# A change to a kernel

A Trainium2 kernel in raw Bass. Each change is traced through the code before it is run; then its result is given, and at the end why.

## The inputs

From the reference program:

~~~python
kernel_name = 'mk_gnn_preln_d1_gnn_r8_57709c'
_drawn_inputs = setup_inputs
def setup_inputs(seed: int=0):
    np.random.seed(seed)
    _w = jnp.asarray
    def _rec_inputs():
        import jax
        import jax.numpy as jnp
        _gk = jax.random.key(seed)
        x = -0.0003713 + 1 * jax.random.normal(jax.random.fold_in(_gk, 1), (12500, 128), jnp.float32)
        src = jax.random.randint(jax.random.fold_in(_gk, 2), (200000,), 0, 12500, jnp.int32)
        dst = jax.random.randint(jax.random.fold_in(_gk, 3), (200000,), 0, 12500, jnp.int32)
        _o = jnp.argsort(dst, stable=True)
        src = src[_o]
        dst = dst[_o]
        return (x, src, dst)
    x, src, dst = _rec_inputs()
    def _L0_gnn_setup():
        import jax, jax.numpy as jnp
        import numpy as np
        N, E, D, H = (12500, 75000, 128, 512)
        key = jax.random.key(seed)
        ks = jax.random.split(key, 9)
        s = 0.05
        return {'z': jax.random.normal(ks[0], (N, D), dtype=jnp.float32), 'edge_index': jax.random.randint(ks[1], (2, E), 0, N, dtype=jnp.int64), 'Wg': jax.random.normal(ks[2], (D, D), dtype=jnp.float32) * s, 'Ws': jax.random.normal(ks[3], (D, D), dtype=jnp.float32) * s, 'bg': jnp.zeros((D,), dtype=jnp.float32), 'W1': jax.random.normal(ks[4], (D, H), dtype=jnp.float32) * s, 'b1': jnp.zeros((H,), dtype=jnp.float32), 'W2': jax.random.normal(ks[5], (H, H), dtype=jnp.float32) * s, 'b2': jnp.zeros((H,), dtype=jnp.float32), 'W3': jax.random.normal(ks[6], (H, D), dtype=jnp.float32) * s, 'b3': jnp.zeros((D,), dtype=jnp.float32)}
    _L0_gnn_all = _L0_gnn_setup()
    _L0_gnn_in = {k: v for k, v in _L0_gnn_all.items() if k in ('Wg', 'Ws', 'bg', 'W1', 'b1', 'W2', 'b2', 'W3', 'b3')}
    del _L0_gnn_all
    return {'x': x, 'src': src, 'dst': dst, 'L0_gnn_Wg': _L0_gnn_in['Wg'], 'L0_gnn_Ws': _L0_gnn_in['Ws'], 'L0_gnn_bg': _L0_gnn_in['bg'], 'L0_gnn_W1': _L0_gnn_in['W1'], 'L0_gnn_b1': _L0_gnn_in['b1'], 'L0_gnn_W2': _L0_gnn_in['W2'], 'L0_gnn_b2': _L0_gnn_in['b2'], 'L0_gnn_W3': _L0_gnn_in['W3'], 'L0_gnn_b3': _L0_gnn_in['b3']}
def setup_inputs(seed=0):
    import zlib
    import numpy as np
    out = dict(_drawn_inputs(seed))
    spreads = {'L0_gnn_bg': (0.0, 0.1),
     'L0_gnn_b1': (0.0, 0.1),
     'L0_gnn_b2': (0.0, 0.1),
     'L0_gnn_b3': (0.0, 0.1)}
    factors = {}
    for name, (base, spread) in spreads.items():
        noise = np.random.default_rng([zlib.crc32(name.encode()), seed]).standard_normal(out[name].shape)
        drawn = base * np.exp(spread * noise) if base else spread * noise
        out[name] = jnp.asarray(drawn.astype(out[name].dtype))
    for name, factor in factors.items():
        out[name] = (out[name] * factor).astype(out[name].dtype)
    return out
~~~

## The kernel

This version passes the check below. Parts that the changes do not touch are left out, as marked.

~~~python
from contextlib import ExitStack
import numpy as np
import concourse.bass as bass
from concourse import mybir
ALU = mybir.AluOpType
ACT = mybir.ActivationFunctionType
AX = mybir.AxisListType
F32 = mybir.dt.float32
F16 = mybir.dt.float16
I32 = mybir.dt.int32
P = 128
ROWS = 16
GT = 8
GPI = 4
AHEAD = 2
RAWG = 6
BLK = 256
SPAN = 1024
SCALE = 1024.0
EPS = 1e-5
def at(eng, sem, value):
    if not isinstance(value, int) or value > 0:
        eng.wait_ge(sem, value)
def wait_alone(eng, sem, value, passed):
    eng.wait_ge(sem, value)
    eng.sem_inc(passed)
def gnn_program(nc, x, src, dst, Wg, Ws, bg, W1, b1, W2, b2, W3, b3, out):
    N, D = x.shape
    E = src.shape[0]
    H = W1.shape[1]
    HC = H // P
    NT = BLK // P
    TILES = -(-E // P)
    GROUPS = -(-TILES // GT)
    TURNS = -(-(GROUPS + AHEAD) // GPI)
    BLOCKS = -(-N // BLK)
    CHUNK = P * ROWS
    CHUNKS = N // CHUNK
    REST = N - CHUNKS * CHUNK
    RP, RR = REST // 2, 2
    TC = CHUNKS + 1
    IC = -(-TILES // P)
    FULLQ = (E // P) - (IC - 1) * P
    ODD = E % P
    TB = -(-IC // 4)
    RAWT = RAWG * GT
    assert D == P and TURNS == BLOCKS + 1 and REST and REST % 2 == 0 and ODD and TILES > RAWT + GPI * GT
    assert IC * P >= (GROUPS + 1) * GT
    assert RAWG == 2 * GPI - AHEAD and AHEAD % 2 == 0 and REST <= 2 * P and CHUNKS >= 3
    def tiles_in(g):
        return min(GT, TILES - g * GT) if isinstance(g, int) else GT
    def group(u, r):
        g = GPI * u + r - AHEAD
        return None if isinstance(g, int) and not 0 <= g < GROUPS else g
    with ExitStack() as ctx:
        def sb(name, shape, dt):
            return ctx.enter_context(nc.sbuf_tensor(name, shape, dt))
        def sem(name):
            return ctx.enter_context(nc.semaphore(name))
        table = nc.dram_tensor("h_table", (N, 2 * D), F16, kind="Internal").ap()
        wg = sb("wg", [P, D], F32)
        ws = sb("ws", [P, D], F32)
        w1 = sb("w1", [P, H], F32)
        w2 = sb("w2", [P, HC, H], F32)
        w3 = sb("w3", [P, HC, D], F32)
        bgc = sb("bgc", [P, 1], F32)
        b1c = sb("b1c", [P, HC], F32)
        b2c = sb("b2c", [P, HC], F32)
        b3r = sb("b3r", [1, D], F32)
# ... lines 70 to 92 left out
        verdict = sb("verdict", [1, 1], F32)
        general = sb("general", [1, 1], I32)
        xin = sb("xin", [P, CHUNKS * ROWS + RR, D], F32)
        raw = sb("raw", [P, RAWG, GT, D], F32)
        hval = sb("hval", [P, 2, ROWS, D], F32)
        pair = sb("pair", [P, 2, ROWS, 2 * D], F16)
        stats = sb("stats", [P, 2, ROWS, 6], F32)
        moments = sb("moments", [P, 2, ROWS, 2], F32)
        sdev = sb("sdev", [P, 2, ROWS], F32)
        scale = sb("scale", [P, 2, ROWS], F32)
        shift = sb("shift", [P, 2, ROWS], F32)
        onehot = sb("onehot", [P, 2, GT, P], F16)
        sums = sb("sums", [P, 2, SPAN], F32)
        tblk = sb("tblk", [P, NT, 2 * D], F16)
        xblk = sb("xblk", [P, NT, D], F32)
        h2T = dense[:, 0:HC * BLK].rearrange("p (c n) -> p c n", c=HC)
        h3T = dense[:, HC * BLK:2 * HC * BLK].rearrange("p (c n) -> p c n", c=HC)
        hownT, count, share, meanT, h1T = (dense[:, (2 * HC + k) * BLK:(2 * HC + k + 1) * BLK] for k in range(5))
        oblk = dense[:, (2 * HC + 5) * BLK:].rearrange("p (t d) -> p t d", t=NT)
        banks = ctx.enter_context(nc.psum_tensor("banks", [P, 8, 512], F32))
        seg_ps = [banks[:, b, 0:2 * P].rearrange("p (k w) -> p k w", k=2) for b in range(2)]
        own_ps = banks[:, 2, 0:BLK]
        out_ps = banks[:, 2, BLK:2 * BLK].rearrange("p (t d) -> p t d", t=NT)
        l1_ps = banks[:, 3, 0:BLK]
        l2_ps = [banks[:, 4 + c // 2, (c % 2) * BLK:(c % 2 + 1) * BLK] for c in range(HC)]
        l3_ps = [banks[:, 6 + c // 2, (c % 2) * BLK:(c % 2 + 1) * BLK] for c in range(HC)]
# ... lines 119 to 123 left out
        weights_in = sem("weights_in")
# ... lines 125 to 152 left out
        scale_done = sem("scale_done")
        shift_ready = sem("shift_ready")
        scaled = sem("scaled")
        high_ready = sem("high_ready")
        pair_ready = sem("pair_ready")
        table_in = [sem(f"table_in{s}") for s in range(2)]
        sums_clear = sem("sums_clear")
# ... lines 160 to 162 left out
        gathered = [sem(f"gathered{s}") for s in range(GPI)]
        onehot_ready = sem("onehot_ready")
        seg_done = sem("seg_done")
        added = sem("added")
        moved = sem("moved")
        xblk_in = sem("xblk_in")
        tblk_in = sem("tblk_in")
        own_turned = sem("own_turned")
        hownT_ready = sem("hownT_ready")
        count_ready = sem("count_ready")
        share_ready = sem("share_ready")
        mean_ready = sem("mean_ready")
        l1_done = sem("l1_done")
        h1_ready = sem("h1_ready")
# ... lines 177 to 181 left out
        oblk_ready = sem("oblk_ready")
        out_in = sem("out_in")
# ... lines 184 to 189 left out
        t_chunk = table[0:CHUNKS * CHUNK, :].rearrange("(c p r) d -> c p r d", p=P, r=ROWS)
        x_rest = x[CHUNKS * CHUNK:N, :].rearrange("(p r) d -> p r d", r=RR)
        t_rest = table[CHUNKS * CHUNK:N, :].rearrange("(p r) d -> p r d", r=RR)
        def chunk_rows(c):
            if c < CHUNKS:
                return P, ROWS, xin[:, c * ROWS:(c + 1) * ROWS]
            if c == CHUNKS:
                return RP, RR, xin[:, CHUNKS * ROWS:CHUNKS * ROWS + RR]
            return P, GT, raw[:, c - TC]
        def table_whole(eng):
            for s in range(2):
                eng.wait_ge(table_in[s], 16 * ((TC + 1 - s) // 2))
        def over_turns(eng, step):
            for u in range(3):
                step(u, u - 2 if u >= 2 else None)
            with eng.Fori(3, TURNS - 1) as u:
                step(u, u - 2)
            step(TURNS - 1, TURNS - 3)
        def over_blocks(eng, step):
            step(0, 0)
            with eng.Fori(1, BLOCKS - 1) as m:
                step(m, m)
            step(BLOCKS - 1, BLOCKS - 1)
        def again_over_blocks(eng, step):
            with eng.Fori(0, BLOCKS - 1) as m:
                step(m, m + BLOCKS)
            step(BLOCKS - 1, 2 * BLOCKS - 1)
        def over_all_tiles(eng, m, step):
            step(0, m * TILES + 1)
            with eng.Fori(1, TILES - 1) as t:
                step(t, m * TILES + t + 1)
            step(TILES - 1, (m + 1) * TILES)
        def is_general(eng):
            eng.wait_ge(general_ready, 1)
            return eng.value_load(general[0:1, 0:1], min_val=0, max_val=1) > 0
        def block_rows(m):
            if isinstance(m, int) and m == BLOCKS - 1:
                left = N - m * BLK
                return [(t, min(P, left - t * P)) for t in range(NT) if left > t * P]
            return None
        block = ctx.enter_context(nc.Block())
        @block.sync
        def _(sp):
            sp.dma_start(raw_idx[:], src[0:RAWT * P].rearrange("(g p j) -> p g j", p=P, j=GT)
                         ).then_inc(raw_idx_in, 16)
            for c in range(CHUNKS):
                sp.dma_start(xin[:, c * ROWS:(c + 1) * ROWS], x_chunk[c]).then_inc(x_in[c], 16)
            sp.dma_start(xin[0:RP, CHUNKS * ROWS:CHUNKS * ROWS + RR], x_rest).then_inc(x_in[CHUNKS], 16)
            for c in range(TC):
                s = c % 2
                p, rows, _held = chunk_rows(c)
                sp.wait_ge(pair_ready, c + 1)
                sp.dma_start(t_chunk[c] if c < CHUNKS else t_rest, pair[0:p, s, 0:rows]).then_inc(table_in[s], 16)
            def dense_io(m, k):
                parts = block_rows(m) or [(0, BLK)]
                inc = 16 * NT // len(parts)
                def rows(dram, t, n):
                    if n == BLK:
                        return dram[bass.ds(m * BLK, BLK), :].rearrange("(t p) d -> p t d", t=NT)
                    return dram[m * BLK + t * P:m * BLK + t * P + n, :]
                def held(buf, t, n):
                    return buf[:] if n == BLK else buf[0:n, t]
                at(sp, oblk_ready, k)
                for t, n in parts:
                    sp.dma_start(held(tblk, t, n), rows(table, t, n)).then_inc(tblk_in, inc)
                for t, n in parts:
                    sp.dma_start(held(xblk, t, n), rows(x, t, n)).then_inc(xblk_in, inc)
                sp.wait_ge(oblk_ready, k + 1)
                for t, n in parts:
                    sp.dma_start(rows(out, t, n), held(oblk, t, n)).then_inc(out_in, inc)
            table_whole(sp)
            over_blocks(sp, dense_io)
            again = is_general(sp)
            sp.wait_ge(out_in, 16 * NT * BLOCKS)
            with sp.If(again):
                again_over_blocks(sp, dense_io)
                sp.wait_ge(out_in, 2 * 16 * NT * BLOCKS)
        @block.gpsimd
        def _(pool):
            nc.gpsimd.memset(ident[:], 0.0).then_inc(ident_zero, 1)
            pool.wait_ge(ident_zero, 1)
            nc.gpsimd.affine_select(out=ident[:], in_=ident[:], compare_op=ALU.not_equal, fill=1.0, base=0,
                                    pattern=[[-1, P]], channel_multiplier=1).then_inc(ident_ready, 1)
            nc.gpsimd.iota(iota[:], pattern=[[1, BLK]], base=0, channel_multiplier=0,
                           allow_small_or_imprecise_dtypes=True).then_inc(iota_ready, 1)
            pool.wait_ge(ident_ready, 1)
            nc.gpsimd.tensor_copy(ident16[:], ident[:]).then_inc(ident_ready, 1)
            nc.gpsimd.iota(origin[:], pattern=[[BLK, TURNS], [0, GPI]], base=-BLK, channel_multiplier=0,
                           allow_small_or_imprecise_dtypes=True).then_inc(iota_ready, 1)
            pool.wait_ge(raw_idx_in, 16)
            for g in range(RAWG):
                for j in range(GT):
                    nc.gpsimd.indirect_dma_start(
                        out=raw[:, g, j, :], out_offset=None, in_=x,
                        in_offset=bass.IndirectOffsetOnAxis(ap=raw_idx[:, g, j:j + 1], axis=0),
                    ).then_inc(raw_in[g], 16)
            table_whole(pool)
            pool.wait_ge(turned, 2 * TB)
            def gather_step(u, m):
                for r in range(GPI):
                    g = group(u, r)
                    if g is None or isinstance(g, int) and g < RAWG:
                        continue
                    wait_alone(pool, idx_ready, g - RAWG + 1, issuing)
                    for j in range(tiles_in(g)):
                        nc.gpsimd.indirect_dma_start(
                            out=msgs[:, r, j, :], out_offset=None, in_=table,
                            in_offset=bass.IndirectOffsetOnAxis(ap=idx_slot[:, r, j:j + 1], axis=0),
                        ).then_inc(gathered[r], 16)
            over_turns(pool, gather_step)
            with pool.If(is_general(pool)):
                def gather_tile(t, n):
                    wait_alone(pool, gen_idx_ready, n, issuing)
                    nc.gpsimd.indirect_dma_start(
                        out=msgs[:, 0, 0, :], out_offset=None, in_=table,
                        in_offset=bass.IndirectOffsetOnAxis(ap=idx_slot[:, 0, 0:1], axis=0),
                    ).then_inc(gen_gathered, 16)
                with pool.Fori(0, BLOCKS) as m:
                    over_all_tiles(pool, m, gather_tile)
        @block.tensor
        def _(pe):
# ... lines 311 to 323 left out
            def segment(u, r):
                g = group(u, r)
                if g is None:
                    return
                b = r % 2
                n = tiles_in(g)
                if isinstance(g, int) and g < RAWG:
                    rows = pair[:, (TC + g) % 2]
                    arrived, count_in = pair_ready, TC + g + 1
                else:
                    rows = msgs[:, r]
                    arrived, count_in = gathered[r], 16 * GT * (u - 2) + 16 * n
                at(pe, added, g - 1)
                pe.wait_ge(onehot_ready, g + 1)
                pe.wait_ge(arrived, count_in)
                for j in range(n):
                    for half in range(2):
                        nc.tensor.matmul(seg_ps[b][:, 0], rows[:, j, half * D:(half + 1) * D],
                                         onehot[:, b, j, :], start=(j == 0 and half == 0),
                                         stop=(j == n - 1 and half == 1))
                for j in range(n):
                    mm = nc.tensor.matmul(seg_ps[b][:, 1], ones16[:], onehot[:, b, j, :],
                                          start=(j == 0), stop=(j == n - 1))
                mm.then_inc(seg_done, 1)
            def turn_own(k):
                pe.wait_ge(tblk_in, 16 * NT * (k + 1))
                at(pe, hownT_ready, k)
                for t in range(NT):
                    for half in range(2):
                        mm = nc.tensor.matmul(own_ps[:, t * P:(t + 1) * P], tblk[:, t, half * D:(half + 1) * D],
                                              ident16[:], start=(half == 0), stop=(half == 1))
                mm.then_inc(own_turned, 1)
            def layer1(k):
                pe.wait_ge(hownT_ready, k + 1)
                nc.tensor.matmul(l1_ps, ws[:], hownT[:], start=True, stop=False)
                pe.wait_ge(mean_ready, k + 1)
                nc.tensor.matmul(l1_ps, wg[:], meanT[:], start=False, stop=True).then_inc(l1_done, 1)
            def layer2(k):
                pe.wait_ge(h1_ready, k + 1)
                for c in range(HC):
                    mm = nc.tensor.matmul(l2_ps[c], w1[:, c * P:(c + 1) * P], h1T[:], start=True, stop=True)
                    if c % 2:
                        mm.then_inc(l2_done, 1)
            def layer3(k):
                pe.wait_ge(h2_ready, HC * (k + 1))
                for c in range(HC):
                    for q in range(HC):
                        mm = nc.tensor.matmul(l3_ps[c], w2[:, q, c * P:(c + 1) * P], h2T[:, q],
                                              start=(q == 0), stop=(q == HC - 1))
                    if c % 2:
                        mm.then_inc(l3_done, 1)
            def layer4(k):
                at(pe, oblk_ready, k)
                for t in range(NT):
                    nc.tensor.matmul(out_ps[:, t], ones32[:], b3r[:], start=True, stop=False)
                    if t == 0:
                        pe.wait_ge(h3_ready, HC * (k + 1))
                    for q in range(HC):
                        mm = nc.tensor.matmul(out_ps[:, t], h3T[:, q, t * P:(t + 1) * P], w3[:, q],
                                              start=False, stop=(q == HC - 1))
                mm.then_inc(l4_done, 1)
# ... lines 385 to 401 left out
                layer3(k)
                layer4(k)
            def step(u, m):
                segment(u, 0)
                if m is not None:
                    turn_own(m)
                segment(u, 1)
                if m is not None:
                    layer1(m)
                segment(u, 2)
                if m is not None:
                    layer2(m)
                segment(u, 3)
                if m is not None:
                    layer3(m)
                    layer4(m)
                if isinstance(u, int) and u == 1:
                    pe.wait_ge(weights_in, 16 * 9)
                    pe.wait_ge(worst_ready, 1)
                    nc.tensor.matmul(excess_ps, worst[:], ident[:], start=True, stop=True
                                     ).then_inc(excess_turned, 1)
                    pe.wait_ge(general_ready, 1)
            pe.wait_ge(dst_turned, TB)
            pe.wait_ge(ident_ready, 2)
            over_turns(pe, step)
            dense_block(BLOCKS - 1, BLOCKS - 1)
# ... lines 428 to 434 left out
        def _(act):
            act.dma_start(raw_dst[:], dst[0:RAWT * P].rearrange("(g p j) -> p g j", p=P, j=GT)
                          ).then_inc(raw_dst_in, 16)
            for k, (a, s) in enumerate(((src, src_in), (dst, dst_in))):
                act.dma_start(stage[:, k, 0:IC - 1, :],
                              a[0:(IC - 1) * P * P].rearrange("(c q e) -> q c e", q=P, e=P)).then_inc(s, 16)
                act.wait_ge(stage_padded, k + 1)
                act.dma_start(stage[0:FULLQ, k, IC - 1, :],
                              a[(IC - 1) * P * P:E - ODD].rearrange("(q e) -> q e", e=P)).then_inc(s, 16)
                act.dma_start(stage[FULLQ:FULLQ + 1, k, IC - 1, 0:ODD],
                              a[E - ODD:E].rearrange("(q e) -> q e", q=1)).then_inc(s, 16)
            def load_weights():
                for to, frm in ((wg[:], Wg), (ws[:], Ws), (w1[:], W1),
                                (w2[:], W2.rearrange("(k p) n -> p k n", p=P)),
                                (w3[:], W3.rearrange("(k p) n -> p k n", p=P)),
                                (bgc[:], bg.rearrange("(p o) -> p o", o=1)),
                                (b1c[:], b1.rearrange("(c p) -> p c", p=P)),
                                (b2c[:], b2.rearrange("(c p) -> p c", p=P)),
                                (b3r[:], b3.rearrange("(o d) -> o d", o=1))):
                    act.dma_start(to, frm, allow_slow_non_contiguous=frm is not W1).then_inc(weights_in, 16)
            def norm_sdev(c):
                s = c % 2
                p, rows, _held = chunk_rows(c)
                act.wait_ge(moments_done, c + 1)
                nc.scalar.activation(sdev[0:p, s, 0:rows], moments[0:p, s, 0:rows, 1], ACT.Sqrt,
                                     bias=eps[0:p, 0:1], scale=1 / SCALE ** 2).then_inc(sdev_ready, 1)
            def norm_scale(c):
                s = c % 2
                p, rows, held = chunk_rows(c)
                at(act, pair_ready, c - 1)
                act.wait_ge(shift_ready, c + 1)
                for r in range(rows):
                    ins = nc.scalar.activation(hval[0:p, s, r], held[0:p, r], ACT.Relu,
                                               bias=shift[0:p, s, r:r + 1], scale=scale[0:p, s, r:r + 1])
                ins.then_inc(scaled, 1)
                act.wait_ge(scaled, c + 1)
                if c - 2 >= TC:
                    act.wait_ge(seg_done, c - 2 - TC + 1)
                elif c >= 2:
                    act.wait_ge(table_in[s], 16 * (c // 2))
                nc.scalar.copy(pair[0:p, s, 0:rows, 0:D], hval[0:p, s, 0:rows]).then_inc(high_ready, 1)
            def cast_stage():
                for k, s in enumerate((src_in, dst_in)):
                    act.wait_ge(s, 48)
                    nc.scalar.copy(stagef[:, k], stage[:, k]).then_inc(stage_cast, 1)
            def take_dst():
                for q in range(TB):
                    n = min(4, IC - 4 * q)
                    act.wait_ge(turned, TB + q + 1)
                    nc.scalar.copy(dst_all[:, 4 * q * P:(4 * q + n) * P], turn_ps[TB + q][:, 0:n * P]
                                   ).then_inc(dst_turned, 1)
# ... lines 486 to 488 left out
            def take_base():
                act.wait_ge(base_spread, 1)
                nc.scalar.copy(base_all[:], base_ps).then_inc(base_ready, 1)
            act.wait_ge(consts_ready, 1)
            norm_sdev(0)
            for c in range(TC + RAWG):
                if c + 1 < TC + RAWG:
                    norm_sdev(c + 1)
                norm_scale(c)
                if c == 0:
                    load_weights()
                if c == 1:
                    cast_stage()
                if c == TC - 3:
                    take_dst()
                if c == TC - 2:
                    take_base()
            act.wait_ge(weights_in, 16 * 9)
            def dense_block(m, k):
                act.wait_ge(own_turned, k + 1)
                nc.scalar.mul(hownT[:], own_ps, 1 / SCALE).then_inc(hownT_ready, 1)
                act.wait_ge(l1_done, k + 1)
# ... lines 511 to 525 left out
        def _(dve):
            nc.vector.memset(stage[:, 0, IC - 1, :], 0).then_inc(stage_padded, 1)
            nc.vector.memset(stage[:, 1, IC - 1, :], N).then_inc(stage_padded, 1)
            nc.vector.memset(eps[:], EPS / SCALE ** 2)
            nc.vector.memset(ones32[:], 1.0)
            nc.vector.memset(ones16[:], 1.0).then_inc(consts_ready, 1)
            def norm_stats(c):
                s = c % 2
                p, rows, held = chunk_rows(c)
                if c < TC:
                    dve.wait_ge(x_in[c], 16)
                else:
                    dve.wait_ge(raw_in[c - TC], 16 * GT)
                for r in range(rows):
                    ins = nc.vector.bn_stats(stats[0:p, s, r], held[0:p, r])
                ins.then_inc(stats_done, 1)
                dve.wait_ge(stats_done, c + 1)
                for r in range(rows):
                    ins = nc.vector.bn_aggr(moments[0:p, s, r], stats[0:p, s, r])
                ins.then_inc(moments_done, 1)
            def norm_shift(c):
                s = c % 2
                p, rows, _held = chunk_rows(c)
                dve.wait_ge(sdev_ready, c + 1)
                nc.vector.reciprocal(scale[0:p, s, 0:rows], sdev[0:p, s, 0:rows]).then_inc(scale_done, 1)
                dve.wait_ge(scale_done, c + 1)
                nc.vector.scalar_tensor_tensor(out=shift[0:p, s, 0:rows], in0=moments[0:p, s, 0:rows, 0],
                                               scalar=-1.0, in1=scale[0:p, s, 0:rows],
                                               op0=ALU.mult, op1=ALU.mult).then_inc(shift_ready, 1)
            def norm_low(c):
                s = c % 2
                p, rows, _held = chunk_rows(c)
                dve.wait_ge(high_ready, c + 1)
                nc.vector.tensor_tensor(pair[0:p, s, 0:rows, D:2 * D], hval[0:p, s, 0:rows],
                                        pair[0:p, s, 0:rows, 0:D], ALU.subtract).then_inc(pair_ready, 1)
            def take_idx():
                for q in range(TB):
                    lo = 4 * q * P
                    hi = min(lo + 4 * P, IC * P)
                    dve.wait_ge(turned, q + 1)
                    nc.vector.tensor_copy(idx_all[:, lo:hi], turn_ps[q][:, 0:hi - lo]).then_inc(idx_turned, 1)
                dve.wait_ge(idx_turned, TB)
                dve.wait_ge(raw_idx_in, 16)
                nc.vector.tensor_copy(idx_all[:, 0:RAWT], raw_idx[:].rearrange("p g j -> p (g j)"))
                for g in range(RAWG, RAWG + GPI):
                    nc.vector.tensor_copy(idx_slot[:, (g + AHEAD) % GPI], idx_all[:, g * GT:(g + 1) * GT]
                                          ).then_inc(idx_ready, 1)
            def take_rel():
                dve.wait_ge(base_ready, 1)
                dve.wait_ge(iota_ready, 2)
                nc.vector.tensor_tensor(rel_all[:].rearrange("p (g j) -> p g j", j=GT),
                                        dst_all[:, 0:GROUPS * GT].rearrange("p (g j) -> p g j", j=GT),
                                        base_all[:].unsqueeze(2).to_broadcast([P, GROUPS, GT]),
                                        ALU.subtract).then_inc(rel_ready, 1)
                nc.vector.tensor_tensor(offset[:], base_all[:], origin[:, AHEAD:AHEAD + GROUPS],
                                        ALU.subtract).then_inc(rel_ready, 1)
                dve.wait_ge(rel_ready, 2)
                nc.vector.tensor_scalar(offset_row[:], offset[0:1, :], 0.0, float(SPAN - P), ALU.max, ALU.min
                                        ).then_inc(offset_ready, 1)
                dve.wait_ge(offset_ready, 1)
# ... lines 586 to 599 left out
            def settle():
                dve.wait_ge(excess_turned, 1)
                nc.vector.tensor_reduce(verdict[:], excess_ps, AX.X, ALU.max).then_inc(verdict_ready, 1)
                dve.wait_ge(verdict_ready, 1)
                nc.vector.tensor_scalar(general[:], verdict[:], 0.0, None, ALU.is_gt).then_inc(general_ready, 1)
            def make_onehot(g, b):
                nc.vector.tensor_tensor(onehot[:, b], iota[:, 0:P].unsqueeze(1).to_broadcast([P, GT, P]),
                                        rel_all[:, bass.ds(g * GT, GT)].unsqueeze(2).to_broadcast([P, GT, P]),
                                        ALU.is_equal).then_inc(onehot_ready, 1)
            def add_sums(g, b):
                first = dve.value_load(offset_row[0:1, bass.ds(g, 1)], min_val=0, max_val=SPAN - P)
                at(dve, added, g)
                dve.wait_ge(seg_done, g + 1)
                window = sums[:, :, bass.ds(first, P)]
                nc.vector.tensor_tensor(window, seg_ps[b], window, ALU.add).then_inc(added, 1)
            def fill_idx(g, r):
                nc.vector.tensor_copy(idx_slot[:, r], idx_all[:, bass.ds(g * GT, GT)]).then_inc(idx_ready, 1)
            def move_on(u):
                if not isinstance(u, int) or u > 1:
                    dve.wait_ge(mean_ready, u - 1)
                parts = SPAN // BLK
                for c in range(parts - 1):
                    nc.vector.tensor_copy(sums[:, :, c * BLK:(c + 1) * BLK], sums[:, :, (c + 1) * BLK:(c + 2) * BLK]
                                          ).then_inc(moved, 1)
                    dve.wait_ge(moved, parts * (u - 1) + c + 1)
                nc.vector.memset(sums[:, :, (parts - 1) * BLK:], 0.0).then_inc(moved, 1)
                wait_alone(dve, moved, parts * u, dve_passed)
            def mean(k, total, number):
                nc.vector.tensor_scalar(count[:], number, 1.0, SCALE, ALU.max, ALU.mult).then_inc(count_ready, 1)
                dve.wait_ge(count_ready, k + 1)
                nc.vector.reciprocal(share[:], count[:]).then_inc(share_ready, 1)
                dve.wait_ge(share_ready, k + 1)
                nc.vector.tensor_tensor(meanT[:], total, share[:], ALU.mult).then_inc(mean_ready, 1)
            def residual(k):
                dve.wait_ge(xblk_in, 16 * NT * (k + 1))
                dve.wait_ge(l4_done, k + 1)
                at(dve, out_in, 16 * NT * k)
                nc.vector.tensor_tensor(oblk[:], out_ps, xblk[:], ALU.add).then_inc(oblk_ready, 1)
            def step(u, m):
                for r in range(GPI):
                    g = group(u, r)
                    if g is None:
                        continue
                    static = isinstance(g, int)
                    if not static or g > 0:
                        add_sums(g - 1, (r - 1) % 2)
                    if static and g == 0:
                        make_onehot(0, 0)
                    if not static or g + 1 < GROUPS:
                        make_onehot(g + 1, (r + 1) % 2)
                    if not static or RAWG < g and g + GPI - 1 < GROUPS:
                        fill_idx(g + GPI - 1, (r + GPI - 1) % GPI)
                    if static and g + 1 < RAWG:
                        if g + 3 < RAWG:
                            norm_stats(TC + g + 3)
                        if g + 2 < RAWG:
                            norm_shift(TC + g + 2)
                        norm_low(TC + g + 1)
                    if r == 0:
                        dve.wait_ge(added, g)
                        if m is not None:
                            mean(m, sums[:, 0, 0:BLK], sums[:, 1, 0:BLK])
                        move_on(u)
                if isinstance(u, int) and u == 1:
                    settle()
                if m is not None:
                    residual(m)
            norm_stats(0)
            for c in range(TC):
                norm_stats(c + 1)
# ... lines 670 to 674 left out
            norm_stats(TC + 1)
            norm_shift(TC)
            norm_low(TC - 1)
            nc.vector.memset(sums[:], 0.0).then_inc(sums_clear, 1)
            take_rel()
            norm_stats(TC + 2)
            norm_shift(TC + 1)
            norm_low(TC)
            dve.wait_ge(sums_clear, 1)
            judge()
            over_turns(dve, step)
            add_sums(GROUPS - 1, (GROUPS - 1) % 2)
            dve.wait_ge(added, GROUPS)
            mean(BLOCKS - 1, sums[:, 0, 0:BLK], sums[:, 1, 0:BLK])
            residual(BLOCKS - 1)
            with dve.If(is_general(dve)):
                def spread_tile(t, n):
                    nc.vector.tensor_copy(idx_slot[:, 0, 0:1], idx_all[:, bass.ds(t, 1)]).then_inc(gen_idx_ready, 1)
                    nc.vector.tensor_scalar(onehot[:, 0, 0:NT, :].rearrange("p t w -> p (t w)"), iota[:],
                                            dst_all[:, bass.ds(t, 1)], None, ALU.is_equal
                                            ).then_inc(gen_onehot, 1)
                    wait_alone(dve, gen_seg, n, dve_passed)
# ... lines 697 to 705 left out
_INS = ['x', 'src', 'dst', 'L0_gnn_Wg', 'L0_gnn_Ws', 'L0_gnn_bg', 'L0_gnn_W1', 'L0_gnn_b1',
        'L0_gnn_W2', 'L0_gnn_b2', 'L0_gnn_W3', 'L0_gnn_b3']
def kernel(**inputs):
# ... lines 709 to 712 left out
    for name in _INS:
        a = np.ascontiguousarray(inputs[name])
        arrays[f"in_{name}_dram"] = a
        args.append(nc.dram_tensor(f"in_{name}_dram", a.shape, mybir.dt.from_np(a.dtype), kind="ExternalInput").ap())
    args.append(nc.dram_tensor("out_0_dram", tuple(inputs['x'].shape), F32, kind="ExternalOutput").ap())
# ... lines 718 to 721 left out
~~~

## The check

Each version is built for the chip and then run in the instruction-level simulator with its race detector on. The run must end, and the outputs must be finite and agree with the reference within bounds. A version can fail by a data race, a semaphore race, a deadlock, NaN or inf, wrong values, a read of memory that it has not written, or a refusal by the build. The simulator fills memory that was never written with NaN and refuses most reads of bytes that still belong to an earlier tile.

## Change 1, to the kernel above

~~~diff
--- before.py
+++ after.py
@@ -10,10 +10,12 @@
 I32 = mybir.dt.int32
 P = 128
 ROWS = 16
+DVE_ROWS = 3
 GT = 8
 GPI = 4
 AHEAD = 2
-RAWG = 6
+RAWG = 10
+OWN = 4
 BLK = 256
 SPAN = 1024
 SCALE = 1024.0
@@ -46,7 +48,7 @@
     RAWT = RAWG * GT
     assert D == P and TURNS == BLOCKS + 1 and REST and REST % 2 == 0 and ODD and TILES > RAWT + GPI * GT
     assert IC * P >= (GROUPS + 1) * GT
-    assert RAWG == 2 * GPI - AHEAD and AHEAD % 2 == 0 and REST <= 2 * P and CHUNKS >= 3
+    assert RAWG == 3 * GPI - AHEAD and AHEAD % 2 == 0 and REST <= 2 * P and CHUNKS >= 3
     def tiles_in(g):
         return min(GT, TILES - g * GT) if isinstance(g, int) else GT
     def group(u, r):
@@ -93,7 +95,7 @@
         verdict = sb("verdict", [1, 1], F32)
         general = sb("general", [1, 1], I32)
         xin = sb("xin", [P, CHUNKS * ROWS + RR, D], F32)
-        raw = sb("raw", [P, RAWG, GT, D], F32)
+        raw = sb("raw", [P, OWN, GT, D], F32)
         hval = sb("hval", [P, 2, ROWS, D], F32)
         pair = sb("pair", [P, 2, ROWS, 2 * D], F16)
         stats = sb("stats", [P, 2, ROWS, 6], F32)
@@ -105,14 +107,16 @@
         sums = sb("sums", [P, 2, SPAN], F32)
         tblk = sb("tblk", [P, NT, 2 * D], F16)
         xblk = sb("xblk", [P, NT, D], F32)
+        tlast = pair[:, 0, 0:NT]
+        xlast = hval[:, 0, 0:NT]
         h2T = dense[:, 0:HC * BLK].rearrange("p (c n) -> p c n", c=HC)
         h3T = dense[:, HC * BLK:2 * HC * BLK].rearrange("p (c n) -> p c n", c=HC)
         hownT, count, share, meanT, h1T = (dense[:, (2 * HC + k) * BLK:(2 * HC + k + 1) * BLK] for k in range(5))
         oblk = dense[:, (2 * HC + 5) * BLK:].rearrange("p (t d) -> p t d", t=NT)
         banks = ctx.enter_context(nc.psum_tensor("banks", [P, 8, 512], F32))
         seg_ps = [banks[:, b, 0:2 * P].rearrange("p (k w) -> p k w", k=2) for b in range(2)]
-        own_ps = banks[:, 2, 0:BLK]
-        out_ps = banks[:, 2, BLK:2 * BLK].rearrange("p (t d) -> p t d", t=NT)
+        own_ps = banks[:, 3, BLK:2 * BLK]
+        out_ps = banks[:, 2, 0:BLK].rearrange("p (t d) -> p t d", t=NT)
         l1_ps = banks[:, 3, 0:BLK]
         l2_ps = [banks[:, 4 + c // 2, (c % 2) * BLK:(c % 2 + 1) * BLK] for c in range(HC)]
         l3_ps = [banks[:, 6 + c // 2, (c % 2) * BLK:(c % 2 + 1) * BLK] for c in range(HC)]
@@ -153,6 +157,7 @@
         scale_done = sem("scale_done")
         shift_ready = sem("shift_ready")
         scaled = sem("scaled")
+        dve_scaled = sem("dve_scaled")
         high_ready = sem("high_ready")
         pair_ready = sem("pair_ready")
         table_in = [sem(f"table_in{s}") for s in range(2)]
@@ -167,6 +172,8 @@
         moved = sem("moved")
         xblk_in = sem("xblk_in")
         tblk_in = sem("tblk_in")
+        xlast_in = sem("xlast_in")
+        tlast_in = sem("tlast_in")
         own_turned = sem("own_turned")
         hownT_ready = sem("hownT_ready")
         count_ready = sem("count_ready")
@@ -190,12 +197,16 @@
         t_chunk = table[0:CHUNKS * CHUNK, :].rearrange("(c p r) d -> c p r d", p=P, r=ROWS)
         x_rest = x[CHUNKS * CHUNK:N, :].rearrange("(p r) d -> p r d", r=RR)
         t_rest = table[CHUNKS * CHUNK:N, :].rearrange("(p r) d -> p r d", r=RR)
+        def raw_rows(g):
+            return raw[:, g] if g < OWN else xin[:, (g - OWN) * GT:(g - OWN + 1) * GT]
         def chunk_rows(c):
             if c < CHUNKS:
                 return P, ROWS, xin[:, c * ROWS:(c + 1) * ROWS]
             if c == CHUNKS:
                 return RP, RR, xin[:, CHUNKS * ROWS:CHUNKS * ROWS + RR]
-            return P, GT, raw[:, c - TC]
+            return P, GT, raw_rows(c - TC)
+        def dve_rows(c):
+            return max(1, DVE_ROWS * chunk_rows(c)[1] // ROWS)
         def table_whole(eng):
             for s in range(2):
                 eng.wait_ge(table_in[s], 16 * ((TC + 1 - s) // 2))
@@ -227,6 +238,8 @@
                 left = N - m * BLK
                 return [(t, min(P, left - t * P)) for t in range(NT) if left > t * P]
             return None
+        def is_last(k):
+            return isinstance(k, int) and k == BLOCKS - 1
         block = ctx.enter_context(nc.Block())
         @block.sync
         def _(sp):
@@ -235,33 +248,55 @@
             for c in range(CHUNKS):
                 sp.dma_start(xin[:, c * ROWS:(c + 1) * ROWS], x_chunk[c]).then_inc(x_in[c], 16)
             sp.dma_start(xin[0:RP, CHUNKS * ROWS:CHUNKS * ROWS + RR], x_rest).then_inc(x_in[CHUNKS], 16)
+            for to, frm in ((wg[:], Wg), (ws[:], Ws), (w1[:], W1),
+                            (w2[:], W2.rearrange("(k p) n -> p k n", p=P)),
+                            (w3[:], W3.rearrange("(k p) n -> p k n", p=P)),
+                            (bgc[:], bg.rearrange("(p o) -> p o", o=1)),
+                            (b1c[:], b1.rearrange("(c p) -> p c", p=P)),
+                            (b2c[:], b2.rearrange("(c p) -> p c", p=P)),
+                            (b3r[:], b3.rearrange("(o d) -> o d", o=1))):
+                sp.dma_start(to, frm, allow_slow_non_contiguous=frm is not W1).then_inc(weights_in, 16)
             for c in range(TC):
                 s = c % 2
                 p, rows, _held = chunk_rows(c)
                 sp.wait_ge(pair_ready, c + 1)
                 sp.dma_start(t_chunk[c] if c < CHUNKS else t_rest, pair[0:p, s, 0:rows]).then_inc(table_in[s], 16)
+            def parts_of(m):
+                parts = block_rows(m) or [(0, BLK)]
+                return [(t, n, 16 * NT // len(parts)) for t, n in parts]
+            def rows(dram, m, t, n):
+                if n == BLK:
+                    return dram[bass.ds(m * BLK, BLK), :].rearrange("(t p) d -> p t d", t=NT)
+                return dram[m * BLK + t * P:m * BLK + t * P + n, :]
+            def held(buf, t, n):
+                return buf[:] if n == BLK else buf[0:n, t]
+            def load_block(m, tbuf, tsem, xbuf, xsem):
+                for t, n, inc in parts_of(m):
+                    sp.dma_start(held(tbuf, t, n), rows(table, m, t, n)).then_inc(tsem, inc)
+                for t, n, inc in parts_of(m):
+                    sp.dma_start(held(xbuf, t, n), rows(x, m, t, n)).then_inc(xsem, inc)
+            def store_block(m, k):
+                sp.wait_ge(oblk_ready, k + 1)
+                for t, n, inc in parts_of(m):
+                    sp.dma_start(rows(out, m, t, n), held(oblk, t, n)).then_inc(out_in, inc)
             def dense_io(m, k):
-                parts = block_rows(m) or [(0, BLK)]
-                inc = 16 * NT // len(parts)
-                def rows(dram, t, n):
-                    if n == BLK:
-                        return dram[bass.ds(m * BLK, BLK), :].rearrange("(t p) d -> p t d", t=NT)
-                    return dram[m * BLK + t * P:m * BLK + t * P + n, :]
-                def held(buf, t, n):
-                    return buf[:] if n == BLK else buf[0:n, t]
                 at(sp, oblk_ready, k)
-                for t, n in parts:
-                    sp.dma_start(held(tblk, t, n), rows(table, t, n)).then_inc(tblk_in, inc)
-                for t, n in parts:
-                    sp.dma_start(held(xblk, t, n), rows(x, t, n)).then_inc(xblk_in, inc)
-                sp.wait_ge(oblk_ready, k + 1)
-                for t, n in parts:
-                    sp.dma_start(rows(out, t, n), held(oblk, t, n)).then_inc(out_in, inc)
+                load_block(m, tblk, tblk_in, xblk, xblk_in)
+                store_block(m, k)
             table_whole(sp)
-            over_blocks(sp, dense_io)
+            dense_io(0, 0)
+            with sp.Fori(1, BLOCKS - 2) as m:
+                dense_io(m, m)
+            sp.wait_ge(oblk_ready, BLOCKS - 2)
+            load_block(BLOCKS - 2, tblk, tblk_in, xblk, xblk_in)
+            load_block(BLOCKS - 1, tlast, tlast_in, xlast, xlast_in)
+            store_block(BLOCKS - 2, BLOCKS - 2)
+            store_block(BLOCKS - 1, BLOCKS - 1)
             again = is_general(sp)
             sp.wait_ge(out_in, 16 * NT * BLOCKS)
             with sp.If(again):
+                sp.sem_inc(tblk_in, 16 * NT)
+                sp.sem_inc(xblk_in, 16 * NT)
                 again_over_blocks(sp, dense_io)
                 sp.wait_ge(out_in, 2 * 16 * NT * BLOCKS)
         @block.gpsimd
@@ -278,9 +313,12 @@
                            allow_small_or_imprecise_dtypes=True).then_inc(iota_ready, 1)
             pool.wait_ge(raw_idx_in, 16)
             for g in range(RAWG):
+                if g >= OWN:
+                    for by in (scaled, dve_scaled):
+                        pool.wait_ge(by, (g - OWN) * GT // ROWS + 1)
                 for j in range(GT):
                     nc.gpsimd.indirect_dma_start(
-                        out=raw[:, g, j, :], out_offset=None, in_=x,
+                        out=raw_rows(g)[:, j, :], out_offset=None, in_=x,
                         in_offset=bass.IndirectOffsetOnAxis(ap=raw_idx[:, g, j:j + 1], axis=0),
                     ).then_inc(raw_in[g], 16)
             table_whole(pool)
@@ -332,7 +370,7 @@
                     arrived, count_in = pair_ready, TC + g + 1
                 else:
                     rows = msgs[:, r]
-                    arrived, count_in = gathered[r], 16 * GT * (u - 2) + 16 * n
+                    arrived, count_in = gathered[r], 16 * GT * (u - 3) + 16 * n
                 at(pe, added, g - 1)
                 pe.wait_ge(onehot_ready, g + 1)
                 pe.wait_ge(arrived, count_in)
@@ -346,11 +384,15 @@
                                           start=(j == 0), stop=(j == n - 1))
                 mm.then_inc(seg_done, 1)
             def turn_own(k):
-                pe.wait_ge(tblk_in, 16 * NT * (k + 1))
-                at(pe, hownT_ready, k)
+                if is_last(k):
+                    pe.wait_ge(tlast_in, 16 * NT)
+                else:
+                    pe.wait_ge(tblk_in, 16 * NT * (k + 1))
+                at(pe, h1_ready, k)
+                tbuf = tlast if is_last(k) else tblk[:]
                 for t in range(NT):
                     for half in range(2):
-                        mm = nc.tensor.matmul(own_ps[:, t * P:(t + 1) * P], tblk[:, t, half * D:(half + 1) * D],
+                        mm = nc.tensor.matmul(own_ps[:, t * P:(t + 1) * P], tbuf[:, t, half * D:(half + 1) * D],
                                               ident16[:], start=(half == 0), stop=(half == 1))
                 mm.then_inc(own_turned, 1)
             def layer1(k):
@@ -402,18 +444,22 @@
                 layer3(k)
                 layer4(k)
             def step(u, m):
-                segment(u, 0)
-                if m is not None:
+                early = m is not None and not (isinstance(u, int) and u == 2)
+                if early:
                     turn_own(m)
-                segment(u, 1)
-                if m is not None:
                     layer1(m)
-                segment(u, 2)
-                if m is not None:
                     layer2(m)
-                segment(u, 3)
-                if m is not None:
                     layer3(m)
+                    if not is_last(m + 1):
+                        layer4(m)
+                for r in range(GPI):
+                    segment(u, r)
+                if m is not None and (not early or is_last(m + 1)):
+                    if not early:
+                        turn_own(m)
+                        layer1(m)
+                        layer2(m)
+                        layer3(m)
                     layer4(m)
                 if isinstance(u, int) and u == 1:
                     pe.wait_ge(weights_in, 16 * 9)
@@ -443,15 +489,6 @@
                               a[(IC - 1) * P * P:E - ODD].rearrange("(q e) -> q e", e=P)).then_inc(s, 16)
                 act.dma_start(stage[FULLQ:FULLQ + 1, k, IC - 1, 0:ODD],
                               a[E - ODD:E].rearrange("(q e) -> q e", q=1)).then_inc(s, 16)
-            def load_weights():
-                for to, frm in ((wg[:], Wg), (ws[:], Ws), (w1[:], W1),
-                                (w2[:], W2.rearrange("(k p) n -> p k n", p=P)),
-                                (w3[:], W3.rearrange("(k p) n -> p k n", p=P)),
-                                (bgc[:], bg.rearrange("(p o) -> p o", o=1)),
-                                (b1c[:], b1.rearrange("(c p) -> p c", p=P)),
-                                (b2c[:], b2.rearrange("(c p) -> p c", p=P)),
-                                (b3r[:], b3.rearrange("(o d) -> o d", o=1))):
-                    act.dma_start(to, frm, allow_slow_non_contiguous=frm is not W1).then_inc(weights_in, 16)
             def norm_sdev(c):
                 s = c % 2
                 p, rows, _held = chunk_rows(c)
@@ -463,16 +500,18 @@
                 p, rows, held = chunk_rows(c)
                 at(act, pair_ready, c - 1)
                 act.wait_ge(shift_ready, c + 1)
-                for r in range(rows):
+                for r in range(dve_rows(c), rows):
                     ins = nc.scalar.activation(hval[0:p, s, r], held[0:p, r], ACT.Relu,
                                                bias=shift[0:p, s, r:r + 1], scale=scale[0:p, s, r:r + 1])
                 ins.then_inc(scaled, 1)
                 act.wait_ge(scaled, c + 1)
+                act.wait_ge(dve_scaled, c + 1)
                 if c - 2 >= TC:
                     act.wait_ge(seg_done, c - 2 - TC + 1)
                 elif c >= 2:
                     act.wait_ge(table_in[s], 16 * (c // 2))
-                nc.scalar.copy(pair[0:p, s, 0:rows, 0:D], hval[0:p, s, 0:rows]).then_inc(high_ready, 1)
+                nc.scalar.activation(pair[0:p, s, 0:rows, 0:D], hval[0:p, s, 0:rows], ACT.Relu
+                                     ).then_inc(high_ready, 1)
             def cast_stage():
                 for k, s in enumerate((src_in, dst_in)):
                     act.wait_ge(s, 48)
@@ -495,8 +534,6 @@
                 if c + 1 < TC + RAWG:
                     norm_sdev(c + 1)
                 norm_scale(c)
-                if c == 0:
-                    load_weights()
                 if c == 1:
                     cast_stage()
                 if c == TC - 3:
@@ -529,6 +566,7 @@
             nc.vector.memset(eps[:], EPS / SCALE ** 2)
             nc.vector.memset(ones32[:], 1.0)
             nc.vector.memset(ones16[:], 1.0).then_inc(consts_ready, 1)
+            nc.vector.memset(sums[:], 0.0).then_inc(sums_clear, 1)
             def norm_stats(c):
                 s = c % 2
                 p, rows, held = chunk_rows(c)
@@ -545,19 +583,25 @@
                 ins.then_inc(moments_done, 1)
             def norm_shift(c):
                 s = c % 2
-                p, rows, _held = chunk_rows(c)
+                p, rows, held = chunk_rows(c)
                 dve.wait_ge(sdev_ready, c + 1)
                 nc.vector.reciprocal(scale[0:p, s, 0:rows], sdev[0:p, s, 0:rows]).then_inc(scale_done, 1)
                 dve.wait_ge(scale_done, c + 1)
                 nc.vector.scalar_tensor_tensor(out=shift[0:p, s, 0:rows], in0=moments[0:p, s, 0:rows, 0],
                                                scalar=-1.0, in1=scale[0:p, s, 0:rows],
                                                op0=ALU.mult, op1=ALU.mult).then_inc(shift_ready, 1)
+                dve.wait_ge(shift_ready, c + 1)
+                for r in range(dve_rows(c)):
+                    ins = nc.vector.tensor_scalar(hval[0:p, s, r], held[0:p, r], scale[0:p, s, r:r + 1],
+                                                  shift[0:p, s, r:r + 1], ALU.mult, ALU.add)
+                ins.then_inc(dve_scaled, 1)
             def norm_low(c):
                 s = c % 2
                 p, rows, _held = chunk_rows(c)
                 dve.wait_ge(high_ready, c + 1)
-                nc.vector.tensor_tensor(pair[0:p, s, 0:rows, D:2 * D], hval[0:p, s, 0:rows],
-                                        pair[0:p, s, 0:rows, 0:D], ALU.subtract).then_inc(pair_ready, 1)
+                nc.vector.scalar_tensor_tensor(out=pair[0:p, s, 0:rows, D:2 * D], in0=hval[0:p, s, 0:rows],
+                                               scalar=0.0, in1=pair[0:p, s, 0:rows, 0:D],
+                                               op0=ALU.max, op1=ALU.subtract).then_inc(pair_ready, 1)
             def take_idx():
                 for q in range(TB):
                     lo = 4 * q * P
@@ -567,7 +611,7 @@
                 dve.wait_ge(idx_turned, TB)
                 dve.wait_ge(raw_idx_in, 16)
                 nc.vector.tensor_copy(idx_all[:, 0:RAWT], raw_idx[:].rearrange("p g j -> p (g j)"))
-                for g in range(RAWG, RAWG + GPI):
+                for g in range(RAWG, RAWG + GPI - 1):
                     nc.vector.tensor_copy(idx_slot[:, (g + AHEAD) % GPI], idx_all[:, g * GT:(g + 1) * GT]
                                           ).then_inc(idx_ready, 1)
             def take_rel():
@@ -631,10 +675,14 @@
                 dve.wait_ge(share_ready, k + 1)
                 nc.vector.tensor_tensor(meanT[:], total, share[:], ALU.mult).then_inc(mean_ready, 1)
             def residual(k):
-                dve.wait_ge(xblk_in, 16 * NT * (k + 1))
+                if is_last(k):
+                    dve.wait_ge(xlast_in, 16 * NT)
+                else:
+                    dve.wait_ge(xblk_in, 16 * NT * (k + 1))
                 dve.wait_ge(l4_done, k + 1)
                 at(dve, out_in, 16 * NT * k)
-                nc.vector.tensor_tensor(oblk[:], out_ps, xblk[:], ALU.add).then_inc(oblk_ready, 1)
+                nc.vector.tensor_tensor(oblk[:], out_ps, xlast if is_last(k) else xblk[:], ALU.add
+                                        ).then_inc(oblk_ready, 1)
             def step(u, m):
                 for r in range(GPI):
                     g = group(u, r)
@@ -643,11 +691,15 @@
                     static = isinstance(g, int)
                     if not static or g > 0:
                         add_sums(g - 1, (r - 1) % 2)
+                    if r == 0:
+                        dve.wait_ge(added, g)
+                        if m is not None:
+                            mean(m, sums[:, 0, 0:BLK], sums[:, 1, 0:BLK])
                     if static and g == 0:
                         make_onehot(0, 0)
                     if not static or g + 1 < GROUPS:
                         make_onehot(g + 1, (r + 1) % 2)
-                    if not static or RAWG < g and g + GPI - 1 < GROUPS:
+                    if not static or RAWG <= g and g + GPI - 1 < GROUPS:
                         fill_idx(g + GPI - 1, (r + GPI - 1) % GPI)
                     if static and g + 1 < RAWG:
                         if g + 3 < RAWG:
@@ -656,14 +708,11 @@
                             norm_shift(TC + g + 2)
                         norm_low(TC + g + 1)
                     if r == 0:
-                        dve.wait_ge(added, g)
-                        if m is not None:
-                            mean(m, sums[:, 0, 0:BLK], sums[:, 1, 0:BLK])
                         move_on(u)
+                    if r == 2 and m is not None:
+                        residual(m)
                 if isinstance(u, int) and u == 1:
                     settle()
-                if m is not None:
-                    residual(m)
             norm_stats(0)
             for c in range(TC):
                 norm_stats(c + 1)
@@ -675,7 +724,6 @@
             norm_stats(TC + 1)
             norm_shift(TC)
             norm_low(TC - 1)
-            nc.vector.memset(sums[:], 0.0).then_inc(sums_clear, 1)
             take_rel()
             norm_stats(TC + 2)
             norm_shift(TC + 1)
@@ -685,7 +733,9 @@
             over_turns(dve, step)
             add_sums(GROUPS - 1, (GROUPS - 1) % 2)
             dve.wait_ge(added, GROUPS)
+            dve.wait_ge(l1_done, BLOCKS - 1)
             mean(BLOCKS - 1, sums[:, 0, 0:BLK], sums[:, 1, 0:BLK])
+            residual(BLOCKS - 2)
             residual(BLOCKS - 1)
             with dve.If(is_general(dve)):
                 def spread_tile(t, n):
~~~

### Trace

1. Hunks in order.
- Constants: `DVE_ROWS = 3`, `RAWG` 6 to 10, `OWN = 4`, and the assert becomes `3 * GPI - AHEAD`.
- `raw` shrinks to 4 groups. Views `tlast` (pair slot 0) and `xlast` (hval slot 0) are new.
- `own_ps` moves to bank 3 columns 256:512, `out_ps` to bank 2 columns 0:256.
- New semaphores are `dve_scaled`, `xlast_in` and `tlast_in`. New helpers include `raw_rows`, `dve_rows` and `is_last`.
- SP takes the weight loads and loads block 48 early into the views. `sem_inc` corrects the counts on the general path.
- Pool raw gathers 4..9 land in `xin`.
- PE: `gathered` uses `u - 3`, `turn_own` waits `h1_ready`, and dense work precedes the segments.
- ACT scales fewer rows, and the high half uses Relu. DVE scales the first rows, and `norm_low` uses max then subtract.
- DVE: the sums memset is earlier, three initial index fills remain, `mean` is earlier, `residual` sits at r == 2, and the tail is reordered.

2. Constants. N=12500 gives CHUNKS=6, REST=212, TC=7, BLOCKS=49. TILES=1563, GROUPS=196, TURNS=50, RAWT=80. The asserts hold: 10 = 12-2, 1563 > 112, 1664 >= 1576. `raw` falls from 24576 to 16384 bytes per partition, so space is no concern beyond small index tiles.

3. Are the groups split correctly? g = 4u+r-2: u=0 has 0,1; u=1 has 2..5; u=2 has 6..9, all static and below 10. The Fori starts at u=3, g=10. `16 * GT * (u - 3) + 16 * n` gives 128 there. At u=49, r=1, n=3 it gives 128*46+48, which matches 46 full gathers and 3 tiles.

4. Index slots. The first fills are groups 10, 11, 12 into slots 0, 1, 2, so `idx_ready` is 3. At g=10 `fill_idx(13, 3)` makes it 4. At g=11 group 14 goes to slot 0 after `add_sums(10)`, whose `seg_done` wait follows PE's wait on the gather of 10. Pool's wait for g=14 is 5, and that fifth fill also proves that msgs slot 0 was consumed. Group 195 waits 186 = 195-10+1. `RAWG <= g` changes nothing for static g up to 9. Counts agree.

5. Gathers into `xin`. Group 4 writes rows 0:8, group 9 writes 40:48. The waited values `(g - OWN) * GT // ROWS + 1` are 1,1,2,2,3,3 for chunks 0,0,1,1,2,2. ACT's reads end at `scaled`. DVE's `bn_stats` reads precede its `dve_scaled` increment, and those stats waited for `x_in[c]`. Both semaphores are awaited, so neither a reader nor the first DMA is left unordered. These early chunks need no raw group, so no cycle arises.

6. The split scaling. `dve_rows` is 3 for 16 rows, 1 for 2 rows, 1 for 8 rows; ACT always keeps at least one row, so `ins` is bound. DVE reads `scale` and `shift` after `scale_done` and after the new `dve.wait_ge(shift_ready, c + 1)`; this satisfies the Trainium skill's VectorE warning that its DRAIN does not protect a read after write. ACT waits `scaled` and `dve_scaled` before reading all of `hval`. DVE rows lack Relu, but ACT's Relu and `op0=ALU.max` apply it in both halves: high = fp16(max(h,0)), low = max(h,0)-high. Correct.

7. Is `hval` overwritten too soon? In the printed part `norm_shift(TC+g+2)` follows `norm_low(TC+g)`, which waited `high_ready`; ACT's read is therefore over, and DVE's own read is covered by the waits on `scale_done` and `shift_ready` that precede the write. ACT writes after `pair_ready` reaches c-1, which covers rows 1 and 2 that DVE wrote at chunk 5. The loop body between is left out; its printed tail has the same order.

8. `pair` for c=7 waits `table_in[1]` 48 (chunks 1,3,5), c=8 waits 64 (0,2,4,6), later ones wait `seg_done`. For c=16 that is 8, segment 7. Fine.

9. Deadlock at u=2? DVE at g=8 adds 7, makes onehot 9, runs `norm_low(TC+9)`, then `residual(0)` waits for `l4_done` 1. PE runs segments 6..9 first. Segment 9 needs `added` 8, `onehot_ready` 10 and `pair_ready` 17, all issued before that residual. Then `layer4(0)` runs and ACT, past its norm loop, serves it. The cycle does not close.

10. Middle trip u=3. `turn_own(1)` needs block 1, loaded after `oblk_ready` 1 from u=2. `layer1(1)` needs `mean_ready` 2; DVE adds group 9 (already segmented), then runs `mean(1)`. `residual(1)` at r=2 needs `layer4(1)`, already ahead of the segments. `meanT` was last read by `layer1(0)`, covered by `residual(0)`.

11. PSUM. Bank 3 now holds own and l1. `turn_own(k)` waits `h1_ready` k, which stands for ACT's read of l1 (that ACT line is left out), and `layer1(k)` waits `hownT_ready` k+1, ACT's own read. The Trainium skill's PSUM page says that first_mm clears a whole bank's bits; layer1's two matmuls have no own matmul between them, and own is consumed before. Among the printed views bank 2 has only `out_ps`, guarded by `oblk_ready` k and `l4_done`. `turn_ps`, `base_ps` and `excess_ps` are left out; dst_turned, the onehot chain and `general_ready` separate them.

12. Last trip. u=49: DVE has g=194 and 195 and skips r=2, so `residual(47)` is missing from the step, but the tail calls `residual(BLOCKS - 2)`. PE does layers 1..3 of block 47, the segments, then layer4. The tail waits `l1_done` 48 before `mean(48)` overwrites `meanT`. h3T of block 47 is read before layer3(48) in PE order, and the `h3_ready` wait in layer4(47) covers ACT's read of l3, if `dense_block` keeps that order (left out).

13. The borrowed buffers. SP's Fori covers 1..46, then waits `oblk_ready` 47. By then raw groups, table stores and norm reads of pair and hval slot 0 are over. Block 48 has parts 128 and 84, each adding 16, giving 32. Partitions 84..127 of t=1 keep finite data from chunk 16, which filled rows 0 and 1 fully; those columns are never stored. `residual(48)` waits `xlast_in` and `out_in` 1536, and store 47 is not blocked.

14. `move_on(u)` still follows `mean` and `added` g, so windows are unchanged. `sums_clear` is still awaited. Weights total 9 increments of 16 on SP. On the general path tblk_in goes 48*32, plus 32, then 50*32 for k=49: consistent. `general_sums` is left out.

15. Weighing. No fault was met on a printed line. The riskiest new access is the gather into `xin` chunks, closed by the Pool waits on `scaled` and `dve_scaled`; the next is bank 3 sharing, closed by `at(pe, h1_ready, k)`. The expected result is a pass, with leftover risk in the omitted lines.

Verdict before the run: it passes the check (chance of passing: 84 in 100).

### Result

The version passed the check.

## Why change 1 passed

A near version failed with a semaphore race:

~~~text
SemaphoreRace: DVE (I-2044) increments semaphore 146:scaled from 2 to 3 and is not ordered after Activation (I-1531)'s wait for it >= 2, which can be met by Activation (I-1529) (incremented it to 2) and also by this update: on hardware the wait may pass after either.
~~~

From that version to this one:

~~~diff
--- before.py
+++ after.py
@@ -158,4 +158,5 @@
         shift_ready = sem("shift_ready")
         scaled = sem("scaled")
+        dve_scaled = sem("dve_scaled")
         high_ready = sem("high_ready")
         pair_ready = sem("pair_ready")
@@ -314,5 +315,6 @@
             for g in range(RAWG):
                 if g >= OWN:
-                    pool.wait_ge(scaled, 2 * ((g - OWN) * GT // ROWS + 1))
+                    for by in (scaled, dve_scaled):
+                        pool.wait_ge(by, (g - OWN) * GT // ROWS + 1)
                 for j in range(GT):
                     nc.gpsimd.indirect_dma_start(
@@ -503,5 +505,6 @@
                                                bias=shift[0:p, s, r:r + 1], scale=scale[0:p, s, r:r + 1])
                 ins.then_inc(scaled, 1)
-                act.wait_ge(scaled, 2 * (c + 1))
+                act.wait_ge(scaled, c + 1)
+                act.wait_ge(dve_scaled, c + 1)
                 if c - 2 >= TC:
                     act.wait_ge(seg_done, c - 2 - TC + 1)
@@ -592,5 +595,5 @@
                     ins = nc.vector.tensor_scalar(hval[0:p, s, r], held[0:p, r], scale[0:p, s, r:r + 1],
                                                   shift[0:p, s, r:r + 1], ALU.mult, ALU.add)
-                ins.then_inc(scaled, 1)
+                ins.then_inc(dve_scaled, 1)
             def norm_low(c):
                 s = c % 2
@@ -609,5 +612,5 @@
                 dve.wait_ge(raw_idx_in, 16)
                 nc.vector.tensor_copy(idx_all[:, 0:RAWT], raw_idx[:].rearrange("p g j -> p (g j)"))
-                for g in range(RAWG, RAWG + GPI):
+                for g in range(RAWG, RAWG + GPI - 1):
                     nc.vector.tensor_copy(idx_slot[:, (g + AHEAD) % GPI], idx_all[:, g * GT:(g + 1) * GT]
                                           ).then_inc(idx_ready, 1)
@@ -697,5 +700,5 @@
                     if not static or g + 1 < GROUPS:
                         make_onehot(g + 1, (r + 1) % 2)
-                    if not static or RAWG < g and g + GPI - 1 < GROUPS:
+                    if not static or RAWG <= g and g + GPI - 1 < GROUPS:
                         fill_idx(g + GPI - 1, (r + GPI - 1) % GPI)
                     if static and g + 1 < RAWG:
~~~

The easiest place to break was the split scaling, where two engines write `hval` and report it. ACT and DVE each have their own semaphore, and `act.wait_ge(scaled, c + 1)` and `act.wait_ge(dve_scaled, c + 1)` each have one incrementing engine, so each value means one chunk by one engine.

In the near version both engines incremented `scaled`, and ACT waited for `2 * (c + 1)`. The message fits c = 0: ACT I-1529 brings the count to 2 and I-1531 waits for 2, but DVE's I-2044, taking it from 2 to 3, is not ordered after that wait. The printed order explains it: ACT issues `norm_sdev(c + 1)` before `norm_scale(c)`, and the printed calls put `norm_shift(TC)` before `norm_low(TC - 1)`, so DVE can scale chunk 1 early. I-2044 is therefore likely chunk 1's DVE increment.

Two DVE increments could then stand for one of each, and the wait could pass before ACT has finished. Pool's `2 * ((g - OWN) * GT // ROWS + 1)` counted the same way, so a gather could overwrite `xin` rows that ACT still reads (not run). The diff also cuts the initial index fills from four to three, which is a separate matter that the message does not report: with four, group 13 is filled again at g = 10, and Pool's wait of 5 for group 14 is met before slot 0 holds its indices (traced, not run). The rule comes from the message: a wait must not be satisfiable by an increment that it does not count and that is ordered neither after it nor after the increments that it counts.

On a chip. No chip run of this version is shown, and a pass in the simulator leaves that open.

The trace in hindsight. The forecast was right. Step 5 decided it, with step 6: both semaphores are awaited before `xin` is overwritten and before `hval` is read. The recounted waits 1,1,2,2,3,3 for groups 4 to 9 hold. Neither step asks whether another engine's increment could meet a wait, the risk that the near version shows. Step 7 partly rested on the left-out chunk loop, step 11 on ACT's unseen l1 read and the unseen placement of `turn_ps`, `base_ps` and `excess_ps`, step 12 on `dense_block`. The pass settles these for the simulated input only; whether the general path ran is not shown.

To carry over. When work reported by one semaphore is split over two engines, check for each wait whether an increment that it does not count, and that is ordered neither after it nor after the increments that it counts, could help to reach its value; a doubled target on a shared count does not by itself prove that both halves are done.
